# Layer norm, causal linear attention, ternary SiLU feed-forward gate and residual

A Trainium2 kernel in raw Bass for eight cores, and a series of changes to it. Each change is traced through the code, then its result is given.

The kernel runs four panels of 1024 rows, each in 160 steps: 32 V projections, 64 Q/K projections, then 64 alternating feed-forward and output projections. Every engine queue walks the same step list, and hand-written semaphores order the queues; the product groups rotate through three PSUM banks in the order of `TURN`. Attention slots trail the Q/K steps: `scores`, `outer` and `outputs` work on one half head at a time, while `state` carries the running sum. Three `big` buffers rotate between normalised input and V, and `xln` and `xn` reuse the bytes of the attention buffers. During the last two fifths of a panel the next panel's rows are loaded, normalised, transposed on the tensor engine and copied into `xbuf`.

## The inputs

The reference program's inputs, by name, type and shape, before any split over the cores:

~~~text
L0_attn_x: float32 [8, 4096, 2048]
L0_attn_Wq: float32 [2048, 2048]
L0_attn_bq: float32 [2048]
L0_attn_Wk: float32 [2048, 2048]
L0_attn_bk: float32 [2048]
L0_attn_Wv: float32 [2048, 2048]
L0_attn_bv: float32 [2048]
L0_attn_Wo: float32 [2048, 2048]
L0_attn_bo: float32 [2048]
L0_ffn_W: float32 [2048, 2048]
L0_ffn_ln_w: float32 [2048]
L0_ffn_ln_b: float32 [2048]
~~~

## The kernel

This version passes the check below.

~~~python
import numpy as np
import ml_dtypes
from contextlib import ExitStack
import concourse.bass as bass
import concourse.mybir as mybir
from concourse.bass_utils import run_bass_kernel_spmd
F32 = mybir.dt.float32
BF16 = mybir.dt.bfloat16
AF = mybir.ActivationFunctionType
ALU = mybir.AluOpType
AX = mybir.AxisListType.X
S = 4096
D = 2048
H = 16
T = 1024
NP = S // T
NT = D // 128
MT = T // 128
EPS_LN = 1e-5
EPS_AT = 1e-6
N_CORES = 8
NG = 160
QK0 = 32
FO0 = 96
NCHUNK = 20
LAST_SLOT = 69
NB = 3
VP = 258
VM = H // 2 * VP
HC = 129
SCALE_SLOT = 18
def tern_slot(hb):
    return 21 + 2 * hb
TERN_AT = {tern_slot(hb): hb for hb in range(32)}
C_AT = {tern_slot(8 * n + 7) + 2: n for n in range(4)}
B_AT = {tern_slot(8 * n + 7) + 3: n for n in range(4)}
def abs_step(a):
    return 16 + 2 * a if a < 8 else QK0 + 2 * (a - 8) + 1
ABS_AT = {abs_step(a): a for a in range(16)}
def ln_step(p, m):
    return 122 + 4 * m if p == 0 else 108 + 6 * m
LN_AT = [{ln_step(p, m): (p + 1) * MT + m for m in range(MT)} if p + 1 < NP else {}
         for p in range(NP)]
def x_step(p, m):
    return ln_step(p, m) - (5 if p == 0 else 6 if m == 0 else 10)
X_AT = [{x_step(p, m): (p + 1) * MT + m for m in range(MT)} if p + 1 < NP else {}
        for p in range(NP)]
def of_fo(i):
    n, m = divmod(i - FO0, 16)
    return n, m % 8, m >= 8
def turn_of_banks():
    turn = []
    for g in range(NP * NG):
        turn.append(("g", g))
        t = g - QK0
        if t == SCALE_SLOT:
            turn.append(("scale", 0))
        if t in C_AT:
            turn.append(("c", C_AT[t]))
        if t in B_AT:
            turn.append(("b", B_AT[t]))
    return turn
TURN = turn_of_banks()
PLACE = {what: k for k, what in enumerate(TURN)}
def v_ones_col(h):
    return h // 2 * VP + h % 2 * 129
def unit(p, h, s):
    return (p * H + h) * 2 + s
def slot_units(t):
    hh, r = divmod(t - 1, 4)
    def head(h, s):
        return (h, s) if 0 <= h < H else None
    if r == 0:
        return head(hh - 2, 1), head(hh - 1, 0), None
    if r == 1:
        return None, None, head(hh - 1, 0)
    if r == 2:
        return head(hh - 1, 0), head(hh - 1, 1), None
    return None, None, head(hh - 1, 1)
def build_nc():
    nc = bass.Bass("TRN2", target_bir_lowering=False, dynamic_dma_scratch_size=8192)
    x_in = nc.dram_tensor("x", [S, D], F32, kind="ExternalInput")
    y_out = nc.dram_tensor("y", [S, D], F32, kind="ExternalOutput")
    wv_in = nc.dram_tensor("w_v", [4, 128, 8192], F32, kind="ExternalInput")
    wqk_in = nc.dram_tensor("w_qk", [8, 128, 8192], F32, kind="ExternalInput")
    wo_in = nc.dram_tensor("w_o", [4, 128, 8192], F32, kind="ExternalInput")
    wf_in = nc.dram_tensor("w_f", [4, 128, 8192], F32, kind="ExternalInput")
    bq_in = nc.dram_tensor("b_q", [128, NT], F32, kind="ExternalInput")
    bk_in = nc.dram_tensor("b_k", [128, NT], F32, kind="ExternalInput")
    bv_in = nc.dram_tensor("b_v", [128, D], F32, kind="ExternalInput")
    bo_in = nc.dram_tensor("b_o", [128, D], F32, kind="ExternalInput")
    lnw_in = nc.dram_tensor("lnw", [128, NT], F32, kind="ExternalInput")
    lnb_in = nc.dram_tensor("lnb", [128, NT], F32, kind="ExternalInput")
    identb_in = nc.dram_tensor("identb", [128, 128], BF16, kind="ExternalInput")
    maskb_in = nc.dram_tensor("maskb", [128, 128], BF16, kind="ExternalInput")
    wscf = nc.dram_tensor("wscf", [4, 128, 8192], BF16, kind="Internal")
    with ExitStack() as ctx:
        e_ = ctx.enter_context
        def sb(name, shape, dt, cx=None):
            return (cx or ctx).enter_context(nc.sbuf_tensor(name, shape, dt))
        ring = [sb(f"ring{i}", [128, 8192], BF16) for i in range(3)]
        state = sb("state", [128, H * HC], F32)
        c_b = sb("c_b", [128, D], F32)
        sg = [sb(f"sg{i}", [128, 512], BF16) for i in range(8)]
        brow = [sb(f"brow{i}", [128, 512], F32) for i in range(2)]
        xy = [sb(f"xy{i}", [128, 512], F32) for i in range(4)]
        identb = sb("identb_s", [128, 128], BF16)
        maskb = sb("maskb_s", [128, 128], BF16)
        ones_b = sb("ones_b", [128, 128], BF16)
        ones_f = sb("ones_f", [128, 128], F32)
        bq = sb("bq", [128, NT], F32)
        bk = sb("bk", [128, NT], F32)
        lnw = sb("lnw_s", [128, NT], F32)
        lnb = sb("lnb_s", [128, NT], F32)
        zi = [sb(f"zi{i}", [128, 4], F32) for i in range(2)]
        lnb3 = sb("lnb3", [128, 3 * NT], BF16)
        lnr = sb("lnr", [128, 2 * NT], F32)
        bst = [sb(f"bst{i}", [128, 24], F32) for i in range(2)]
        mv = [sb(f"mv{i}", [128, 2], F32) for i in range(2)]
        lst = [sb(f"lst{i}", [128, 4], F32) for i in range(2)]
        r2 = sb("r2", [128, 2 * MT], F32)
        eps_ln = sb("eps_ln", [128, 1], F32)
        wstat = sb("wstat", [128, 16], F32)
        wsum = sb("wsum", [128, 1], F32)
        first_ln = sb("first_ln", [128, 1], F32)
        thr = sb("thr", [128, 2], F32)
        with ExitStack() as cx:
            ee = [sb(f"ee{i}", [128, 512], F32, cx) for i in range(2)]
            er = [sb(f"er{i}", [128, 512], F32, cx) for i in range(2)]
        with ExitStack() as cx:
            tf = [sb(f"tf{i}", [128, 512], F32, cx) for i in range(2)]
            to = [sb(f"to{i}", [128, 512], F32, cx) for i in range(2)]
            with ExitStack() as cy:
                qh = [sb(f"qh{i}", [128, T], BF16, cy) for i in range(2)]
                kh = [sb(f"kh{i}", [128, T], BF16, cy) for i in range(2)]
                ktok = [sb(f"ktok{i}", [128, 512], BF16, cy) for i in range(4)]
                am = [sb(f"am{i}", [128, 512], BF16, cy) for i in range(2)]
                otok = [sb(f"otok{i}", [128, 512], BF16, cy) for i in range(4)]
                ch = sb("ch", [128, 3 * HC], F32, cy)
                kvb = [sb(f"kvb{i}", [128, 4 * HC], BF16, cy) for i in range(2)]
                c3 = sb("c3", [128, 512], F32, cy)
            with ExitStack() as cy:
                xln = [sb(f"xln{i}", [128, D], F32, cy) for i in range(2)]
                xn = [sb(f"xn{i}", [128, D], BF16, cy) for i in range(2)]
                big = [sb(f"big{i}", [128, MT * VM], BF16, cy) for i in range(2)]
                with ExitStack() as cz:
                    stg = [sb(f"stg{i}", [128, D], F32, cz) for i in range(2)]
                    tern = [sb(f"tern{i}", [128, D], BF16, cz) for i in range(4)]
                with ExitStack() as cz:
                    wpr = [sb(f"wpr{i}", [128, 2 * D], BF16, cz) for i in range(2)]
                big.append(sb("big2", [128, MT * VM], BF16, cy))
                xfirst = xln + stg
        pj = [e_(nc.psum_tensor(f"pj{i}", [128, 512], F32)) for i in range(NB)]
        px = [e_(nc.psum_tensor(f"px{i}", [128, 512], F32)) for i in range(2)]
        pa = e_(nc.psum_tensor("pa", [128, 512], F32))
        po = e_(nc.psum_tensor("po", [128, 512], F32))
        pz = e_(nc.psum_tensor("pz", [128, 512], F32))
        pxt = [t.ap().bitcast(BF16) for t in px]
        ptr = pxt + [t.ap().bitcast(BF16) for t in (pa, po)]
        def sem(name):
            return e_(nc.semaphore(name))
        s_id = sem("id")
        s_ini = sem("ini")
        s_w = [[sem(f"w{i}_{j}") for j in range(4)] for i in range(3)]
        s_x = [sem(f"x{i}") for i in range(4)]
        s_xr = [sem(f"xr{i}") for i in range(4)]
        s_ys = [sem(f"ys{i}") for i in range(4)]
        s_br = [sem(f"br{i}") for i in range(2)]
        s_kt = [sem(f"kt{i}") for i in range(4)]
        s_ot = [sem(f"ot{i}") for i in range(4)]
        s_stg = [sem(f"stg{i}") for i in range(2)]
        s_wst = [sem(f"wst{i}") for i in range(2)]
        s_mm = sem("mm")
        s_scl = sem("scl")
        s_tr = sem("tr")
        s_cmm = sem("cmm")
        s_bmm = sem("bmm")
        s_a = sem("a")
        s_kv = sem("kv")
        s_out = sem("out")
        s_aseq = sem("aseq")
        s_evq = sem("evq")
        s_silu = sem("silu")
        s_abs = sem("abs")
        s_wp = sem("wp")
        s_xc = sem("xc")
        s_c3 = sem("c3")
        s_cb = sem("cb")
        s_s0 = sem("s0")
        s_s13 = sem("s13")
        s_r = sem("r")
        s_r2 = sem("r2")
        s_vseq = sem("vseq")
        s_vini = sem("vini")
        s_lnb = sem("lnb")
        s_kq = sem("kq")
        s_vev = sem("vev")
        s_fev = sem("fev")
        s_oev = sem("oev")
        s_yd = sem("yd")
        s_am = sem("am")
        s_ch = sem("ch")
        s_st = sem("st")
        s_nrm = sem("nrm")
        s_bn = sem("bn")
        s_xn = sem("xn")
        s_ter = sem("ter")
        s_wsum = sem("wsum")
        s_thr = sem("thr")
        INI_ALL = 5 * 16
        def xbuf(p):
            return big[(2 * p) % 3]
        def vbuf(p):
            return big[(2 * p + 1) % 3]
        def outs(p, h, s):
            return bass.AP(vbuf(p), s * 4 * VM + h * 128,
                           [[MT * VM, 128], [VM, 4], [1, 128]])
        def kv_out(u, j):
            if j < 3:
                return px[u % 2][:, j * HC:(j + 1) * HC]
            return pz[:, u % 2 * HC:(u % 2 + 1) * HC]
        def o_out(j):
            if j < 3:
                return po[:, j * HC:(j + 1) * HC]
            return pz[:, 2 * HC:3 * HC]
        def blocks(ap):
            return ap.rearrange("p (j c) -> p j c", c=128)
        block = e_(nc.Block())
        @block.sync
        def _(sync):
            def load_first(m):
                if m >= 4:
                    sync.wait_ge(s_xn, m - 3)
                sync.dma_start(out=xfirst[m % 4][:, :],
                               in_=x_in[m * 128:(m + 1) * 128, :]
                               ).then_inc(s_x[m % 4], 16)
            def load_x(g):
                if g % MT == 0:
                    sync.wait_ge(s_nrm, g // MT * 32)
                    for b in range(4):
                        sync.wait_ge(s_ot[b], 16 * 8 * (g // MT))
                sync.wait_ge(s_xn, g - 1)
                sync.dma_start(out=xln[g % 2][:, :],
                               in_=x_in[g * 128:(g + 1) * 128, :]
                               ).then_inc(s_x[g % 2], 16)
            def load_bias(p, e):
                k = p * 8 + e
                if 2 <= e < 6:
                    sync.wait_ge(s_vev, p * 32 + (e - 1) * 8)
                elif e >= 6:
                    sync.wait_ge(s_oev, p * 32 + (e - 5) * 8)
                elif p > 0:
                    sync.wait_ge(s_oev, (p - 1) * 32 + (e + 3) * 8)
                src = (bv_in, bo_in)[e // 4]
                n = e % 4
                sync.dma_start(
                    out=brow[k % 2][:, :],
                    in_=src[:, n * 512:(n + 1) * 512]
                    ).then_inc(s_br[k % 2], 16)
            def transpose_k(u, p, h, s):
                sync.wait_ge(s_kq, p * 64 + h * 4 + 2 + s + 1)
                if u >= 4:
                    sync.wait_ge(s_kv, u - 3)
                sync.dma_start_transpose(out=blocks(ktok[u % 4][:, :]),
                                         in_=kh[h % 2][:, s * 512:(s + 1) * 512]
                                         ).then_inc(s_kt[u % 4], 16)
            def transpose_out(u, p, h, s):
                sync.wait_ge(s_nrm, u + 1)
                sync.dma_start_transpose(out=outs(p, h, s), in_=otok[u % 4][:, :]
                                         ).then_inc(s_ot[u % 4], 16)
            def load_piece(k):
                n, q = divmod(k % 16, 4)
                if k < 2:
                    sync.wait_ge(s_xn, MT)
                elif k < 18:
                    sync.wait_ge(s_abs, k - 1)
                else:
                    sync.wait_ge(s_wst[k % 2], 16 * ((k - 16) // 2))
                sync.dma_start(out=stg[k % 2][:, :],
                               in_=wf_in[n, :, q * D:(q + 1) * D]
                               ).then_inc(s_stg[k % 2], 16)
            def store_piece(b):
                n, q = divmod(b, 4)
                sync.wait_ge(s_wp, 2 * b + 2)
                sync.dma_start(out=wscf[n, :, q * D:(q + 1) * D],
                               in_=wpr[b % 2][:, 0:D]
                               ).then_inc(s_wst[b % 2], 16)
            def ternary(i):
                t = i - QK0
                if i == 13:
                    sync.wait_ge(s_mm, 12)
                    load_piece(0)
                    load_piece(1)
                if i - 1 in ABS_AT:
                    load_piece(ABS_AT[i - 1] + 2)
                if t - 1 in TERN_AT and TERN_AT[t - 1] % 2 == 1:
                    store_piece(TERN_AT[t - 1] // 2)
                if t - 2 in TERN_AT and TERN_AT[t - 2] % 2 == 1:
                    b = TERN_AT[t - 2] // 2
                    if b < 14:
                        load_piece(b + 18)
            load_first(0)
            load_first(1)
            load_bias(0, 0)
            sync.wait_ge(s_w[0][1], 16)
            load_first(2)
            sync.wait_ge(s_w[0][2], 16)
            load_first(3)
            load_bias(0, 1)
            for m in range(4, MT):
                load_first(m)
            for p in range(NP):
                for i in range(NG):
                    if QK0 <= i <= QK0 + LAST_SLOT:
                        t = i - QK0
                        z = slot_units(t)[0]
                        if z:
                            transpose_out(unit(p, *z), p, *z)
                        if i < FO0 and t % 4 >= 2:
                            transpose_k(unit(p, t // 4, t % 2), p, t // 4, t % 2)
                    if p == 0:
                        ternary(i)
                    if i in (8, 16, 24, 32):
                        load_bias(p, i // 8 + 1)
                    if i < FO0:
                        continue
                    n, m, o = of_fo(i)
                    if i in X_AT[p]:
                        load_x(X_AT[p][i])
                    if o and m == 7:
                        if n < 2:
                            load_bias(p, 6 + n)
                        elif p + 1 < NP:
                            load_bias(p + 1, n - 2)
        @block.gpsimd
        def _(gpsimd):
            def load_chunk(c):
                p, ci = divmod(c, NCHUNK)
                sl = c % 3
                if c >= 3:
                    gpsimd.wait_ge(s_mm, 8 * (c - 2))
                if ci < 4:
                    src = wv_in[ci, :, :]
                elif ci < 12:
                    src = wqk_in[ci - 4, :, :]
                elif ci % 2 == 0:
                    n = (ci - 12) // 2
                    src = wscf[n, :, :]
                    if p == 0:
                        gpsimd.wait_ge(s_wst[0], 16 * (2 * n + 2))
                        gpsimd.wait_ge(s_wst[1], 16 * (2 * n + 2))
                else:
                    src = wo_in[(ci - 12) // 2, :, :]
                for j in range(4):
                    gpsimd.dma_start(out=ring[sl][:, j * D:(j + 1) * D],
                                     in_=src[:, j * D:(j + 1) * D]
                                     ).then_inc(s_w[sl][j], 16)
            def store_y(k):
                pn, m = divmod(k, 8)
                p, n = divmod(pn, 4)
                g = p * MT + m
                gpsimd.wait_ge(s_yd, k + 1)
                gpsimd.dma_start(
                    out=y_out[g * 128:(g + 1) * 128, n * 512:(n + 1) * 512],
                    in_=xy[k % 4][:, :]).then_inc(s_ys[k % 4], 16)
            load_chunk(0)
            gpsimd.wait_ge(s_xn, 5)
            load_chunk(1)
            gpsimd.wait_ge(s_mm, 6)
            load_chunk(2)
            for p in range(NP):
                for i in range(NG):
                    c = p * NCHUNK + (i + 1) // 8 + 2
                    if i % 8 == 7 and c < NP * NCHUNK:
                        load_chunk(c)
                    k = p * NG + i - 1
                    if k > FO0 and (k % NG == NG - 1 or i - 1 >= FO0):
                        n, m, o = of_fo(k % NG)
                        if o:
                            store_y((k // NG * 4 + n) * 8 + m)
            store_y(NP * 32 - 1)
            for i in range(4):
                gpsimd.wait_ge(s_ys[i], 16 * (NP * 32 // 4))
        @block.scalar
        def _(scalar):
            chain = 0
            def chained(i):
                nonlocal chain
                chain += 1
                i.then_inc(s_aseq, 1)
                scalar.wait_ge(s_aseq, chain)
            def ln_rs(g):
                i = g % 2
                p, m = divmod(g, MT)
                r2c = (p % 2) * MT + m
                scalar.wait_ge(s_bn, g + 1)
                chained(scalar.activation(lst[i][:, 0:1], mv[i][:, 1:2], AF.Ln,
                                          bias=eps_ln[:, :]))
                scalar.activation(lst[i][:, 1:2], lst[i][:, 0:1], AF.Exp, scale=-0.5
                                  ).then_inc(s_r, 1)
                chained(scalar.activation(lst[i][:, 2:3], lst[i][:, 0:1], AF.Exp,
                                          scale=-1.0))
                chained(scalar.activation(lst[i][:, 3:4], mv[i][:, 1:2], AF.Ln,
                                          bias=eps_ln[:, :], scale=lst[i][:, 2:3]))
                scalar.activation(r2[:, r2c:r2c + 1], lst[i][:, 3:4], AF.Exp,
                                  scale=-0.5).then_inc(s_r2, 1)
            def evict_qk(p, t):
                h, r = divmod(t, 4)
                j = p * 64 + t
                b = (bq, bk)[r // 2]
                scalar.wait_ge(s_mm, p * NG + QK0 + t + 1)
                bank = pj[PLACE["g", p * NG + QK0 + t] % NB]
                if j >= 2:
                    scalar.wait_ge(s_kq, j - 1)
                if p > 0 and t < 2:
                    scalar.wait_ge(s_yd, p * 32)
                scalar.activation(ee[j % 2][:, :], bank[:, :], AF.Exp,
                                  bias=b[:, h:h + 1])
                scalar.activation(er[j % 2][:, :], bank[:, :], AF.Relu,
                                  bias=b[:, h:h + 1]).then_inc(s_evq, 1)
            def state_first(u, h):
                if u % 2 == 1:
                    scalar.wait_ge(s_st, u)
                elif u >= 32:
                    scalar.wait_ge(s_st, u - 30)
                if u >= 2:
                    scalar.wait_ge(s_out, u - 1)
                scalar.copy(kvb[u % 2][:, 0:HC], state[:, h * HC:(h + 1) * HC]
                            ).then_inc(s_s0, 1)
            def state_rest(u):
                scalar.wait_ge(s_ch, u + 1)
                scalar.copy(kvb[u % 2][:, HC:4 * HC], ch[:, :]).then_inc(s_s13, 1)
            def attention(p, t):
                _, a, kv = slot_units(t)
                if a:
                    state_first(unit(p, *a), a[0])
                if kv:
                    state_rest(unit(p, *kv))
            def silu(p, n, m):
                j = (p * 4 + n) * 8 + m
                scalar.wait_ge(s_fev, j + 1)
                if j >= 8:
                    scalar.wait_ge(s_yd, j - 7)
                scalar.activation(sg[m][:, :], tf[j % 2][:, :], AF.Silu
                                  ).then_inc(s_silu, 1)
            def abs_piece(a):
                scalar.wait_ge(s_stg[a % 2], 16 * (a // 2 + 1))
                scalar.activation(stg[a % 2][:, :], stg[a % 2][:, :], AF.Abs,
                                  accum_out=wstat[:, a:a + 1]).then_inc(s_abs, 1)
            def weigh_piece(hb):
                b = hb // 2
                scalar.wait_ge(s_ter, hb + 1)
                for i in range(2):
                    c0 = (hb % 2) * 1024 + i * 512
                    k = (2 * hb + i) % 16
                    last = scalar.activation(
                        wpr[b % 2][:, c0:c0 + 512],
                        tern[b % 4][:, c0:c0 + 512], AF.Copy, scale=lnw[:, k:k + 1])
                last.then_inc(s_wp, 1)
            def ternary(i):
                t = i - QK0
                if i in ABS_AT:
                    abs_piece(ABS_AT[i])
                if t - 1 in TERN_AT:
                    weigh_piece(TERN_AT[t - 1])
                if t in C_AT:
                    n = C_AT[t]
                    scalar.wait_ge(s_cmm, n + 1)
                    if n > 0:
                        scalar.wait_ge(s_bmm, n)
                    scalar.copy(c3[0:3, :], pj[PLACE["c", n] % NB][0:3, :]
                                ).then_inc(s_c3, 1)
                if t in B_AT:
                    n = B_AT[t]
                    scalar.wait_ge(s_bmm, n + 1)
                    scalar.copy(c_b[:, n * 512:(n + 1) * 512],
                                pj[PLACE["b", n] % NB][:, :]).then_inc(s_cb, 1)
            def load_xr(p, n, m):
                k = (p * 4 + n) * 8 + m
                if k >= 4:
                    scalar.wait_ge(s_ys[k % 4], 16 * (k // 4))
                g = p * MT + m
                scalar.dma_start(out=xy[k % 4][:, :],
                               in_=x_in[g * 128:(g + 1) * 128, n * 512:(n + 1) * 512]
                               ).then_inc(s_xr[k % 4], 16)
            def copy_x(m):
                p = m // MT
                for half in range(2):
                    scalar.wait_ge(s_tr, 2 * m + half + 1)
                    last = scalar.copy(
                        xbuf(p)[:, 0:NT * T].rearrange("p (i t) -> p i t", t=T)[
                            :, half * 8:half * 8 + 8,
                            m % MT * 128:(m % MT + 1) * 128],
                        blocks(ptr[(2 * m + half) % 4][:, :]))
                last.then_inc(s_xc, 1)
            scalar.dma_start(out=identb[:, :], in_=identb_in[:, :]).then_inc(s_id, 16)
            scalar.dma_start(out=maskb[:, :], in_=maskb_in[:, :]).then_inc(s_ini, 16)
            scalar.dma_start(out=bq[:, :], in_=bq_in[:, :]).then_inc(s_ini, 16)
            scalar.dma_start(out=bk[:, :], in_=bk_in[:, :]).then_inc(s_ini, 16)
            scalar.dma_start(out=lnw[:, :], in_=lnw_in[:, :]).then_inc(s_ini, 16)
            scalar.dma_start(out=lnb[:, :], in_=lnb_in[:, :]).then_inc(s_ini, 16)
            scalar.wait_ge(s_vini, 1)
            scalar.activation(first_ln[:, :], eps_ln[:, :], AF.Ln)
            ln_rs(0)
            for m in range(MT):
                copy_x(m)
                if m <= 2:
                    ln_rs(m + 1)
                if 2 <= m < MT - 2:
                    ln_rs(m + 2)
            scalar.wait_ge(s_ini, INI_ALL)
            for p in range(NP):
                for i in range(NG):
                    t = i - QK0
                    if QK0 <= i < FO0:
                        evict_qk(p, t)
                    if 0 <= t <= LAST_SLOT:
                        attention(p, t)
                    if i >= FO0:
                        n, m, o = of_fo(i)
                        if not o:
                            silu(p, n, m)
                    if p == 0:
                        ternary(i)
                    if i in LN_AT[p]:
                        ln_rs(LN_AT[p][i])
                    if i - 3 in LN_AT[p]:
                        copy_x(LN_AT[p][i - 3])
                    if i >= FO0:
                        if not o and m < 4:
                            load_xr(p, n, m)
                        if o and 2 <= m < 6:
                            load_xr(p, n, m + 2)
        @block.vector
        def _(vector):
            chain = 0
            def chained(i):
                nonlocal chain
                chain += 1
                i.then_inc(s_vseq, 1)
                vector.wait_ge(s_vseq, chain)
            def ln_stats(g):
                i = g % 2
                if g < MT:
                    xs = xfirst[g % 4]
                    vector.wait_ge(s_x[g % 4], 16 * (g // 4 + 1))
                else:
                    xs = xln[i]
                    vector.wait_ge(s_x[i], 16 * (2 + (g - MT) // 2 + 1))
                for j in range(4):
                    last = vector.bn_stats(bst[i][:, j * 6:(j + 1) * 6],
                                           xs[:, j * 512:(j + 1) * 512])
                chained(last)
                if g >= 2:
                    vector.wait_ge(s_r2, g - 1)
                vector.bn_aggr(mv[i][:, :], bst[i][:, :]).then_inc(s_bn, 1)
            def ln_apply(g):
                i = g % 2
                xs = xfirst[g % 4] if g < MT else xln[i]
                vector.wait_ge(s_r, g + 1)
                if g == MT:
                    vector.wait_ge(s_cb, 4)
                if g >= 2:
                    vector.wait_ge(s_tr, 2 * (g - 1))
                vector.tensor_scalar(xn[i][:, :], xs[:, :], mv[i][:, 0:1],
                                     lst[i][:, 1:2], ALU.subtract, ALU.mult
                                     ).then_inc(s_xn, 1)
            def evict_v(p, n, m):
                k = p * 8 + n
                vector.wait_ge(s_mm, p * NG + n * 8 + m + 1)
                if m == 0:
                    vector.wait_ge(s_br[k % 2], 16 * (k // 2 + 1))
                dst = bass.AP(vbuf(p), m * VM + n * 2 * VP,
                              [[MT * VM, 128], [VP, 2], [130, 2], [1, 128]])
                def heads(ap):
                    return ap.rearrange("p (a b c) -> p a b c", b=2, c=128)
                vector.tensor_tensor(dst, heads(pj[PLACE["g", p * NG + n * 8 + m] % NB][:, :]),
                                     heads(brow[k % 2][:, :]), ALU.add).then_inc(s_vev, 1)
            def ones_v(p):
                vector.wait_ge(s_mm, p * NG + 1)
                vector.memset(bass.AP(vbuf(p), 128,
                                      [[MT * VM, 128], [VM, MT], [VP, H // 2], [1, 2]]), 1.0)
            def finish_qk(p, t):
                h, r = divmod(t, 4)
                s = r % 2
                u = unit(p, h, s)
                j = p * 64 + t
                dst = (qh, kh)[r // 2][h % 2]
                vector.wait_ge(s_evq, j + 1)
                if u >= 4:
                    vector.wait_ge(s_out if r < 2 else s_kv, u - 3)
                vector.scalar_tensor_tensor(
                    dst[:, s * 512:(s + 1) * 512], ee[j % 2][:, :], 1.0,
                    er[j % 2][:, :], ALU.min, ALU.add).then_inc(s_kq, 1)
            def mask(u):
                vector.wait_ge(s_a, u + 1)
                if u >= 2:
                    vector.wait_ge(s_out, u - 1)
                vector.tensor_tensor(
                    blocks(am[u % 2][:, :]), blocks(pa[:, :]),
                    maskb[:, :].unsqueeze(1).broadcast_to([128, 4, 128]),
                    ALU.mult).then_inc(s_am, 1)
            def states(u, h):
                st = state[:, h * HC:(h + 1) * HC]
                vector.wait_ge(s_kv, u + 1)
                if u > 0:
                    vector.wait_ge(s_s13, u)
                    vector.wait_ge(s_st, u)
                chained(vector.tensor_tensor(ch[:, 0:HC], st, kv_out(u, 0), ALU.add))
                chained(vector.tensor_tensor(ch[:, HC:2 * HC], ch[:, 0:HC],
                                             kv_out(u, 1), ALU.add))
                vector.tensor_tensor(ch[:, 2 * HC:3 * HC], ch[:, HC:2 * HC],
                                     kv_out(u, 2), ALU.add).then_inc(s_ch, 1)
                vector.wait_ge(s_ch, u + 1)
                vector.wait_ge(s_s0, u + 1)
                vector.tensor_tensor(st, ch[:, 2 * HC:3 * HC], kv_out(u, 3), ALU.add
                                     ).then_inc(s_st, 1)
            def normalise(u, h):
                zc, vc = (128, 0) if h % 2 == 0 else (0, 1)
                first = po[:, 0:3 * HC].rearrange("p (j c) -> p j c", c=HC)
                z, r = zi[0], zi[1]
                vector.wait_ge(s_out, u + 1)
                vector.tensor_scalar(z[:, 0:3], first[:, :, zc], EPS_AT, None, ALU.add)
                chained(vector.tensor_scalar(z[:, 3:4], o_out(3)[:, zc:zc + 1], EPS_AT,
                                             None, ALU.add))
                chained(vector.reciprocal(r[:, :], z[:, :]))
                if u >= 4:
                    vector.wait_ge(s_ot[u % 4], 16 * (u // 4))
                vector.tensor_tensor(
                    blocks(otok[u % 4][:, 0:384]), first[:, :, vc:vc + 128],
                    r[:, 0:3].unsqueeze(2).broadcast_to([128, 3, 128]), ALU.mult)
                vector.tensor_scalar(otok[u % 4][:, 384:512], o_out(3)[:, vc:vc + 128],
                                     r[:, 3:4], None, ALU.mult).then_inc(s_nrm, 1)
            def attention(p, t):
                z, a, kv = slot_units(t)
                if z:
                    normalise(unit(p, *z), z[0])
                if a:
                    mask(unit(p, *a))
                if kv:
                    states(unit(p, *kv), kv[0])
            def split_lnb():
                part = lnb3[:, :].rearrange("p (i c) -> p i c", c=3)
                rest = [lnr[:, 0:NT], lnr[:, NT:2 * NT]]
                chained(vector.tensor_copy(part[:, :, 0], lnb[:, :]))
                chained(vector.tensor_tensor(rest[0], lnb[:, :], part[:, :, 0],
                                             ALU.subtract))
                chained(vector.tensor_copy(part[:, :, 1], rest[0]))
                chained(vector.tensor_tensor(rest[1], rest[0], part[:, :, 1],
                                             ALU.subtract))
                vector.tensor_copy(part[:, :, 2], rest[1]).then_inc(s_lnb, 1)
            def threshold():
                vector.wait_ge(s_abs, 16)
                vector.reduce_sum(wsum[:, :], wstat[:, :], axis=AX).then_inc(s_wsum, 1)
            def threshold_out():
                tot = pj[PLACE["scale", 0] % NB]
                vector.wait_ge(s_scl, 1)
                vector.tensor_scalar(thr[:, 0:1], tot[:, 0:1], 0.5 / (D * D), None,
                                     ALU.mult)
                vector.tensor_scalar(thr[:, 1:2], tot[:, 0:1], -0.5 / (D * D), None,
                                     ALU.mult).then_inc(s_thr, 1)
            def ternary(hb):
                b = hb // 2
                k = 16 + b
                c0 = (hb % 2) * 1024
                t = tern[b % 4][:, c0:c0 + 1024]
                w = stg[k % 2][:, c0:c0 + 1024]
                vector.wait_ge(s_stg[k % 2], 16 * (k // 2 + 1))
                vector.wait_ge(s_thr, 1)
                if b >= 4:
                    vector.wait_ge(s_cmm, b // 4)
                    vector.wait_ge(s_wp, hb - 7)
                chained(vector.tensor_scalar(t, w, thr[:, 1:2], None, ALU.is_lt))
                vector.scalar_tensor_tensor(t, w, thr[:, 0:1], t, ALU.is_gt,
                                            ALU.subtract).then_inc(s_ter, 1)
            def evict_f(p, n, m):
                j = (p * 4 + n) * 8 + m
                i = FO0 + n * 16 + m
                vector.wait_ge(s_mm, p * NG + i + 1)
                if j >= 2:
                    vector.wait_ge(s_silu, j - 1)
                if p == 0 and m == 0:
                    vector.wait_ge(s_cb, n + 1)
                if n == 0 and m == 0:
                    vector.wait_ge(s_r2, (p + 1) * MT)
                r2c = (p % 2) * MT + m
                vector.scalar_tensor_tensor(
                    tf[j % 2][:, :], pj[PLACE["g", p * NG + i] % NB][:, :], r2[:, r2c:r2c + 1],
                    c_b[:, n * 512:(n + 1) * 512], ALU.mult, ALU.add
                    ).then_inc(s_fev, 1)
            def evict_o(p, n, m):
                j = (p * 4 + n) * 8 + m
                i = FO0 + n * 16 + 8 + m
                k = p * 8 + 4 + n
                vector.wait_ge(s_mm, p * NG + i + 1)
                if m == 0:
                    vector.wait_ge(s_br[k % 2], 16 * (k // 2 + 1))
                if j >= 2:
                    vector.wait_ge(s_yd, j - 1)
                vector.tensor_tensor(to[j % 2][:, :],
                                     pj[PLACE["g", p * NG + i] % NB][:, :],
                                     brow[k % 2][:, :], ALU.add).then_inc(s_oev, 1)
                vector.wait_ge(s_oev, j + 1)
                vector.wait_ge(s_silu, j + 1)
                chained(vector.tensor_tensor(to[j % 2][:, :], to[j % 2][:, :],
                                             sg[m][:, :], ALU.mult))
                vector.wait_ge(s_xr[j % 4], 16 * (j // 4 + 1))
                vector.tensor_tensor(xy[j % 4][:, :], to[j % 2][:, :], xy[j % 4][:, :],
                                     ALU.add).then_inc(s_yd, 1)
            vector.memset(eps_ln[:, :], EPS_LN)
            vector.memset(ones_b[:, :], 1.0)
            vector.memset(ones_f[:, :], 1.0)
            vector.memset(state[:, :], 0.0).then_inc(s_vini, 1)
            ln_stats(0)
            ln_apply(0)
            ln_stats(1)
            ln_apply(1)
            ln_stats(2)
            ln_apply(2)
            ln_stats(3)
            for p in range(NP):
                for i in range(NG):
                    t = i - QK0
                    if p == 0 and i + 4 < MT:
                        ln_stats(i + 4)
                    if p == 0 and i + 3 < MT:
                        ln_apply(i + 3)
                    if p == 0 and i == QK0:
                        vector.wait_ge(s_ini, INI_ALL)
                        split_lnb()
                    if i == 0:
                        ones_v(p)
                    if i < QK0:
                        evict_v(p, i // 8, i % 8)
                    if 0 <= t <= LAST_SLOT:
                        attention(p, t)
                    if QK0 <= i < FO0:
                        finish_qk(p, t)
                    if i >= FO0:
                        n, m, o = of_fo(i)
                        if o:
                            evict_o(p, n, m)
                        else:
                            evict_f(p, n, m)
                    if p == 0:
                        if t == SCALE_SLOT - 1:
                            threshold()
                        if t == SCALE_SLOT:
                            threshold_out()
                        if t in TERN_AT:
                            ternary(TERN_AT[t])
                    if i in LN_AT[p]:
                        ln_stats(LN_AT[p][i])
                    if i - 1 in LN_AT[p]:
                        ln_apply(LN_AT[p][i - 1])
        @block.tensor
        def _(tensor):
            def take_bank(what):
                k = PLACE[what]
                if k >= NB:
                    kind, n = TURN[k - NB]
                    if kind == "scale":
                        tensor.wait_ge(s_thr, 1)
                    elif kind == "c":
                        tensor.wait_ge(s_c3, n + 1)
                    elif kind == "b":
                        tensor.wait_ge(s_cb, n + 1)
                    else:
                        p, i = divmod(n, NG)
                        if i < QK0:
                            tensor.wait_ge(s_vev, p * 32 + i + 1)
                        elif i < FO0:
                            tensor.wait_ge(s_evq, p * 64 + i - QK0 + 1)
                        elif (i - FO0) % 16 < 8:
                            tensor.wait_ge(
                                s_fev, p * 32 + (i - FO0) // 16 * 8 + i % 8 + 1)
                        else:
                            tensor.wait_ge(
                                s_oev, p * 32 + (i - FO0) // 16 * 8 + i % 8 + 1)
                return pj[k % NB]
            def wait_chunk(c, j):
                tensor.wait_ge(s_w[c % 3][j], 16 * (c // 3 + 1))
            def rows(p, i, c, src, m):
                bank = take_bank(("g", p * NG + i))
                for k in range(NT):
                    if p == 0 and i + 1 < MT and k == (8 if i == 0 else 4):
                        transpose_x(i + 1)
                    if i % 8 == 0 and k % 4 == 0:
                        wait_chunk(c, k // 4)
                    last = tensor.matmul(
                        bank[:, :], src(k, m), ring[c % 3][:, k * 512:(k + 1) * 512],
                        start=(k == 0), stop=(k == NT - 1))
                last.then_inc(s_mm, 1)
            def columns(p, h, r, c):
                bank = take_bank(("g", p * NG + QK0 + h * 4 + r))
                x = xbuf(p)
                base = (r // 2) * 4096 + (h % 2) * 128
                tok = (r % 2) * 512
                for k in range(NT):
                    if h % 2 == 0 and r % 2 == 0 and k % 8 == 0:
                        wait_chunk(c, r + k // 8)
                    last = tensor.matmul(
                        bank[:, :],
                        ring[c % 3][:, base + k * 256:base + k * 256 + 128],
                        x[:, k * T + tok:k * T + tok + 512],
                        start=(k == 0), stop=(k == NT - 1))
                last.then_inc(s_mm, 1)
            def scores(u, p, h, s):
                q, k = qh[h % 2], kh[h % 2]
                tensor.wait_ge(s_kq, p * 64 + h * 4 + 2 + s + 1)
                if u > 0:
                    tensor.wait_ge(s_am, u)
                for j in range(4):
                    c0 = s * 512 + j * 128
                    last = tensor.matmul(pa[:, j * 128:(j + 1) * 128],
                                         k[:, c0:c0 + 128], q[:, c0:c0 + 128],
                                         start=True, stop=True)
                last.then_inc(s_a, 1)
            def outer(u, p, h, s):
                tensor.wait_ge(s_kt[u % 4], 16 * (u // 4 + 1))
                if u >= 2:
                    tensor.wait_ge(s_st, u - 1)
                if u > 0:
                    tensor.wait_ge(s_nrm, u)
                for j in range(4):
                    v0 = (s * 4 + j) * VM + v_ones_col(h)
                    last = tensor.matmul(kv_out(u, j),
                                         ktok[u % 4][:, j * 128:(j + 1) * 128],
                                         vbuf(p)[:, v0:v0 + HC],
                                         start=True, stop=True)
                last.then_inc(s_kv, 1)
            def outputs(u, p, h, s):
                q = qh[h % 2]
                tensor.wait_ge(s_am, u + 1)
                tensor.wait_ge(s_s0, u + 1)
                tensor.wait_ge(s_s13, u + 1)
                tensor.wait_ge(s_st, u + 1)
                for j in range(4):
                    c0 = s * 512 + j * 128
                    v0 = (s * 4 + j) * VM + v_ones_col(h)
                    tensor.matmul(o_out(j), q[:, c0:c0 + 128],
                                  kvb[u % 2][:, j * HC:(j + 1) * HC],
                                  start=True, stop=False)
                    last = tensor.matmul(o_out(j), am[u % 2][:, j * 128:(j + 1) * 128],
                                         vbuf(p)[:, v0:v0 + HC],
                                         start=False, stop=True)
                last.then_inc(s_out, 1)
            def attention(p, t):
                z, a, kv = slot_units(t)
                if z:
                    outputs(unit(p, *z), p, *z)
                if a:
                    scores(unit(p, *a), p, *a)
                if kv:
                    outer(unit(p, *kv), p, *kv)
            def ternary(t):
                if t == SCALE_SLOT:
                    bank = take_bank(("scale", 0))
                    tensor.wait_ge(s_wsum, 1)
                    tensor.matmul(bank[:, 0:1], ones_f[:, :], wsum[:, :],
                                  start=True, stop=True).then_inc(s_scl, 1)
                if t in C_AT:
                    n = C_AT[t]
                    bank = take_bank(("c", n))
                    tensor.wait_ge(s_ter, 8 * n + 8)
                    tensor.wait_ge(s_lnb, 1)
                    for k in range(NT):
                        c0 = (k % 4) * 512
                        last = tensor.matmul(bank[0:3, :], lnb3[:, k * 3:(k + 1) * 3],
                                             tern[k // 4][:, c0:c0 + 512],
                                             start=(k == 0), stop=(k == NT - 1))
                    last.then_inc(s_cmm, 1)
                if t in B_AT:
                    n = B_AT[t]
                    bank = take_bank(("b", n))
                    tensor.wait_ge(s_c3, n + 1)
                    tensor.matmul(bank[:, :], ones_f[0:3, :], c3[0:3, :],
                                  start=True, stop=True).then_inc(s_bmm, 1)
            def transpose_x(m):
                tensor.wait_ge(s_xn, m + 1)
                if m >= 2:
                    tensor.wait_ge(s_xc, m - 1)
                for half in range(2):
                    bank = ptr[(2 * m + half) % 4]
                    for k in range(8):
                        c0 = (half * 8 + k) * 128
                        last = tensor.transpose(bank[:, k * 128:(k + 1) * 128],
                                                xn[m % 2][:, c0:c0 + 128],
                                                identb[:, :])
                    last.then_inc(s_tr, 1)
            tensor.wait_ge(s_vini, 1)
            tensor.wait_ge(s_id, 16)
            transpose_x(0)
            for p in range(NP):
                def xtile(k, m):
                    c0 = k * T + m * 128
                    return xbuf(p)[:, c0:c0 + 128]
                def otile(k, m):
                    c0 = m * VM + k * 128
                    return vbuf(p)[:, c0:c0 + 128]
                for i in range(NG):
                    t = i - QK0
                    c = p * NCHUNK + i // 8
                    if i < MT:
                        if p == 0:
                            tensor.wait_ge(s_xc, i + 1)
                        else:
                            tensor.wait_ge(s_xc, p * MT + i + 1)
                    if i == QK0 + 4:
                        tensor.wait_ge(s_vev, (p + 1) * 32)
                    if i == FO0 + 8:
                        tensor.wait_ge(s_ot[0], 16 * 8 * (p + 1))
                        tensor.wait_ge(s_ot[2], 16 * 8 * (p + 1))
                    if i == FO0 + 12:
                        tensor.wait_ge(s_ot[1], 16 * 8 * (p + 1))
                        tensor.wait_ge(s_ot[3], 16 * 8 * (p + 1))
                    if i < QK0:
                        rows(p, i, c, xtile, i % 8)
                    elif i < FO0:
                        columns(p, t // 4, t % 4, c)
                    elif of_fo(i)[2]:
                        rows(p, i, c, otile, i % 8)
                    else:
                        rows(p, i, c, xtile, i % 8)
                    if 0 <= t <= LAST_SLOT:
                        attention(p, t)
                    if p == 0:
                        ternary(t)
                    if i - 3 in LN_AT[p]:
                        transpose_x(LN_AT[p][i - 3])
    return nc
_NC_CACHE = {}
def _get_nc():
    if "nc" not in _NC_CACHE:
        _NC_CACHE["nc"] = build_nc()
    return _NC_CACHE["nc"]
def kernel(L0_attn_x, L0_attn_Wq, L0_attn_bq, L0_attn_Wk, L0_attn_bk,
           L0_attn_Wv, L0_attn_bv, L0_attn_Wo, L0_attn_bo,
           L0_ffn_W, L0_ffn_ln_w, L0_ffn_ln_b):
    nc = _get_nc()
    x = np.ascontiguousarray(np.asarray(L0_attn_x, dtype=np.float32))
    def colmajor16(v):
        return np.ascontiguousarray(
            np.asarray(v, dtype=np.float32).reshape(NT, 128).T)
    def tiles(w, width):
        w = np.asarray(w, dtype=np.float32).reshape(NT, 128, D // width, width)
        return np.ascontiguousarray(w.transpose(2, 1, 0, 3)).reshape(
            D // width, 128, NT * width)
    def row(v):
        return np.ascontiguousarray(np.tile(
            np.asarray(v, dtype=np.float32).reshape(1, D), (128, 1)))
    common = {
        "w_v": tiles(L0_attn_Wv, 512),
        "w_qk": np.ascontiguousarray(np.concatenate(
            [tiles(L0_attn_Wq, 256), tiles(L0_attn_Wk, 256)], axis=2)),
        "w_o": tiles(L0_attn_Wo, 512),
        "w_f": tiles(L0_ffn_W, 512),
        "b_q": colmajor16(L0_attn_bq),
        "b_k": colmajor16(L0_attn_bk),
        "b_v": row(L0_attn_bv),
        "b_o": row(L0_attn_bo),
        "lnw": colmajor16(L0_ffn_ln_w),
        "lnb": colmajor16(L0_ffn_ln_b),
        "identb": np.eye(128, dtype=ml_dtypes.bfloat16),
        "maskb": np.triu(np.ones((128, 128), dtype=ml_dtypes.bfloat16)),
    }
    in_maps = []
    for b in range(N_CORES):
        m = dict(common)
        m["x"] = np.ascontiguousarray(x[b])
        in_maps.append(m)
    res = run_bass_kernel_spmd(nc, in_maps, core_ids=list(range(N_CORES)))
    out = np.stack([res.results[b]["y"] for b in range(N_CORES)], axis=0)
    return out
~~~

## The check

Each version is built for the chip and then run in the instruction-level simulator with its race detector on. The run must end, and the outputs must be finite and agree with the reference within bounds. A version can fail by a data race (a PSUM bank conflict among them), a semaphore race, a deadlock, NaN or inf, wrong values, a read of memory that it has not written, or a refusal by the build. The simulator fills memory that was never written with NaN and refuses most reads of bytes that still belong to an earlier tile.

## Change 1, to the kernel above

~~~diff
--- before.py
+++ after.py
@@ -23,7 +23,7 @@
 QK0 = 32
 FO0 = 96
 NCHUNK = 20
-LAST_SLOT = 69
+LAST_SLOT = 68
 NB = 3
 VP = 258
 VM = H // 2 * VP
@@ -41,10 +41,6 @@
     return 122 + 4 * m if p == 0 else 108 + 6 * m
 LN_AT = [{ln_step(p, m): (p + 1) * MT + m for m in range(MT)} if p + 1 < NP else {}
          for p in range(NP)]
-def x_step(p, m):
-    return ln_step(p, m) - (5 if p == 0 else 6 if m == 0 else 10)
-X_AT = [{x_step(p, m): (p + 1) * MT + m for m in range(MT)} if p + 1 < NP else {}
-        for p in range(NP)]
 def of_fo(i):
     n, m = divmod(i - FO0, 16)
     return n, m % 8, m >= 8
@@ -67,7 +63,7 @@
 def unit(p, h, s):
     return (p * H + h) * 2 + s
 def slot_units(t):
-    hh, r = divmod(t - 1, 4)
+    hh, r = divmod(t, 4)
     def head(h, s):
         return (h, s) if 0 <= h < H else None
     if r == 0:
@@ -163,6 +159,7 @@
         s_ini = sem("ini")
         s_w = [[sem(f"w{i}_{j}") for j in range(4)] for i in range(3)]
         s_x = [sem(f"x{i}") for i in range(4)]
+        s_xt = [sem(f"xt{i}") for i in range(2)]
         s_xr = [sem(f"xr{i}") for i in range(4)]
         s_ys = [sem(f"ys{i}") for i in range(4)]
         s_br = [sem(f"br{i}") for i in range(2)]
@@ -243,6 +240,15 @@
                 sync.dma_start(out=xln[g % 2][:, :],
                                in_=x_in[g * 128:(g + 1) * 128, :]
                                ).then_inc(s_x[g % 2], 16)
+            def transpose_x(g):
+                p, m = divmod(g, MT)
+                if m == 0:
+                    sync.wait_ge(s_mm, (p - 1) * NG)
+                sync.wait_ge(s_xn, g + 1)
+                sync.dma_start_transpose(
+                    out=xbuf(p)[:, 0:NT * T].rearrange(
+                        "p (i t) -> p i t", t=T)[:, :, m * 128:(m + 1) * 128],
+                    in_=xn[g % 2][:, :]).then_inc(s_xt[g % 2], 16)
             def load_bias(p, e):
                 k = p * 8 + e
                 if 2 <= e < 6:
@@ -325,8 +331,11 @@
                     if i < FO0:
                         continue
                     n, m, o = of_fo(i)
-                    if i in X_AT[p]:
-                        load_x(X_AT[p][i])
+                    ahead = 5 if p == 0 else 10
+                    if i + ahead in LN_AT[p]:
+                        load_x(LN_AT[p][i + ahead])
+                    if i - 2 in LN_AT[p] and p > 0:
+                        transpose_x(LN_AT[p][i - 2])
                     if o and m == 7:
                         if n < 2:
                             load_bias(p, 6 + n)
@@ -524,7 +533,7 @@
                         ternary(i)
                     if i in LN_AT[p]:
                         ln_rs(LN_AT[p][i])
-                    if i - 3 in LN_AT[p]:
+                    if i - 3 in LN_AT[p] and p == 0:
                         copy_x(LN_AT[p][i - 3])
                     if i >= FO0:
                         if not o and m < 4:
@@ -560,8 +569,10 @@
                 vector.wait_ge(s_r, g + 1)
                 if g == MT:
                     vector.wait_ge(s_cb, 4)
-                if g >= 2:
+                if 2 <= g < 2 * MT + 2:
                     vector.wait_ge(s_tr, 2 * (g - 1))
+                elif g >= 2 * MT + 2:
+                    vector.wait_ge(s_xt[i], 16 * ((g - 2 * MT) // 2))
                 vector.tensor_scalar(xn[i][:, :], xs[:, :], mv[i][:, 0:1],
                                      lst[i][:, 1:2], ALU.subtract, ALU.mult
                                      ).then_inc(s_xn, 1)
@@ -904,8 +915,11 @@
                     if i < MT:
                         if p == 0:
                             tensor.wait_ge(s_xc, i + 1)
+                        elif p == 1:
+                            tensor.wait_ge(s_xc, MT + i + 1)
                         else:
-                            tensor.wait_ge(s_xc, p * MT + i + 1)
+                            g = (p - 2) * MT + i
+                            tensor.wait_ge(s_xt[g % 2], 16 * (g // 2 + 1))
                     if i == QK0 + 4:
                         tensor.wait_ge(s_vev, (p + 1) * 32)
                     if i == FO0 + 8:
@@ -926,8 +940,8 @@
                         attention(p, t)
                     if p == 0:
                         ternary(t)
-                    if i - 3 in LN_AT[p]:
-                        transpose_x(LN_AT[p][i - 3])
+                        if i - 3 in LN_AT[p]:
+                            transpose_x(LN_AT[p][i - 3])
     return nc
 _NC_CACHE = {}
 def _get_nc():
~~~

The change runs the attention slots one step earlier, replaces the `transpose_x`/`copy_x` path for panels two and three by DMA transposes counted on `s_xt`, and issues `load_x` by a fixed lead. Two things are to be checked: whether the sync queue issues every `transpose_out` that `load_x` awaits on `s_ot` before that wait, and whether all readers of `xbuf(p)`'s storage have finished when `transpose_x` writes it.

With `divmod(t, 4)`, `slot_units` gives `head(15, 1)` as `z` at t = 68, so sync issues a panel's last `transpose_out` at step 100. In panel one that is unit 63, the sixteenth transpose counted on `s_ot[3]`. `LN_AT[1]` begins at step 108 and `ahead` is 10, so `load_x(16)` stands at step 98. Its `s_nrm` wait for 64 is met by `normalise` on the vector queue. It then asks 16 * 8 * 2 = 256 of every `s_ot[b]`. Units up to 62 are issued, which fills `s_ot[0]` to `s_ot[2]`; `s_ot[3]` has fifteen transposes, one short. The missing one comes two steps later on this same queue.

`xbuf(2)` is `big[1]`, formerly `vbuf(0)`. `transpose_x(16)` awaits `s_mm` at 160, raised by panel zero's last `otile` group, so that place is ordered; the call, at step 110, lies behind the blocked wait.

The tensor queue runs on to `i == FO0 + 12`, where it asks the same 256 of `s_ot[3]`. The vector queue then lacks `s_mm`, scalar and gpsimd lack the vector queue, and nothing moves.

Verdict: it deadlocks.

Result: the version deadlocked.

~~~text
DeadlockException: Deadlock detected!
simulate(): machine quiescent with 5 timeline(s) still parked — deadlock:
  Core 0: SP waits for an instruction of its own.
  Core 0: SP is stuck at I-522 (EventSemaphore, just before kernel.py:240): ot3 (Sem137) is 240 and must be >= 256. SP I-526 (DmaTransposeAnt, kernel.py:275) would add 16, but comes 4 instructions after this wait, on the same engine; 16 more instructions would add to it.
  Core 0: PL is stuck at I-1213 (EventSemaphore, just before kernel.py:372): yd (Sem169) is 36 and must be >= 37. DVE I-7250 (TensorTensor, kernel.py:719) would add 1, but comes 8 instructions after I-7242, where DVE is stuck; 91 more instructions would add to it.
[cut]
~~~

## Change 2, to the kernel above

~~~diff
--- before.py
+++ after.py
@@ -38,11 +38,20 @@
     return 16 + 2 * a if a < 8 else QK0 + 2 * (a - 8) + 1
 ABS_AT = {abs_step(a): a for a in range(16)}
 def ln_step(p, m):
-    return 122 + 4 * m if p == 0 else 108 + 6 * m
+    if p == 0:
+        return 122 + 4 * m
+    return 5 + 6 * m if m < 4 else 108 + 12 * (m - 4)
 LN_AT = [{ln_step(p, m): (p + 1) * MT + m for m in range(MT)} if p + 1 < NP else {}
          for p in range(NP)]
+def by_dma(g):
+    return g >= 2 * MT and g % MT < 4
+def nth(g):
+    if g < 2 * MT:
+        return g
+    p, m = divmod(g, MT)
+    return (p - 2) * 4 + m if m < 4 else 2 * MT + (p - 2) * 4 + m - 4
 def x_step(p, m):
-    return ln_step(p, m) - (5 if p == 0 else 6 if m == 0 else 10)
+    return ln_step(p, m) - (5 if p == 0 or m < 4 else 6 if m == 4 else 10)
 X_AT = [{x_step(p, m): (p + 1) * MT + m for m in range(MT)} if p + 1 < NP else {}
         for p in range(NP)]
 def of_fo(i):
@@ -163,6 +172,7 @@
         s_ini = sem("ini")
         s_w = [[sem(f"w{i}_{j}") for j in range(4)] for i in range(3)]
         s_x = [sem(f"x{i}") for i in range(4)]
+        s_xt = [sem(f"xt{i}") for i in range(2)]
         s_xr = [sem(f"xr{i}") for i in range(4)]
         s_ys = [sem(f"ys{i}") for i in range(4)]
         s_br = [sem(f"br{i}") for i in range(2)]
@@ -235,14 +245,24 @@
                                in_=x_in[m * 128:(m + 1) * 128, :]
                                ).then_inc(s_x[m % 4], 16)
             def load_x(g):
-                if g % MT == 0:
-                    sync.wait_ge(s_nrm, g // MT * 32)
+                p, m = divmod(g, MT)
+                if m == (0 if p == 1 else 4):
+                    sync.wait_ge(s_nrm, p * 32)
                     for b in range(4):
-                        sync.wait_ge(s_ot[b], 16 * 8 * (g // MT))
+                        sync.wait_ge(s_ot[b], 16 * 8 * p)
                 sync.wait_ge(s_xn, g - 1)
                 sync.dma_start(out=xln[g % 2][:, :],
                                in_=x_in[g * 128:(g + 1) * 128, :]
                                ).then_inc(s_x[g % 2], 16)
+            def transpose_x(g):
+                p, m = divmod(g, MT)
+                if m == 0:
+                    sync.wait_ge(s_mm, (p - 1) * NG)
+                sync.wait_ge(s_xn, g + 1)
+                sync.dma_start_transpose(
+                    out=xbuf(p)[:, 0:NT * T].rearrange(
+                        "p (i t) -> p i t", t=T)[:, :, m * 128:(m + 1) * 128],
+                    in_=xn[g % 2][:, :]).then_inc(s_xt[nth(g) % 2], 16)
             def load_bias(p, e):
                 k = p * 8 + e
                 if 2 <= e < 6:
@@ -322,11 +342,13 @@
                         ternary(i)
                     if i in (8, 16, 24, 32):
                         load_bias(p, i // 8 + 1)
+                    if i in X_AT[p]:
+                        load_x(X_AT[p][i])
+                    if i - 2 in LN_AT[p] and by_dma(LN_AT[p][i - 2]):
+                        transpose_x(LN_AT[p][i - 2])
                     if i < FO0:
                         continue
                     n, m, o = of_fo(i)
-                    if i in X_AT[p]:
-                        load_x(X_AT[p][i])
                     if o and m == 7:
                         if n < 2:
                             load_bias(p, 6 + n)
@@ -485,13 +507,14 @@
                                ).then_inc(s_xr[k % 4], 16)
             def copy_x(m):
                 p = m // MT
+                q = nth(m)
                 for half in range(2):
-                    scalar.wait_ge(s_tr, 2 * m + half + 1)
+                    scalar.wait_ge(s_tr, 2 * q + half + 1)
                     last = scalar.copy(
                         xbuf(p)[:, 0:NT * T].rearrange("p (i t) -> p i t", t=T)[
                             :, half * 8:half * 8 + 8,
                             m % MT * 128:(m % MT + 1) * 128],
-                        blocks(ptr[(2 * m + half) % 4][:, :]))
+                        blocks(ptr[(2 * q + half) % 4][:, :]))
                 last.then_inc(s_xc, 1)
             scalar.dma_start(out=identb[:, :], in_=identb_in[:, :]).then_inc(s_id, 16)
             scalar.dma_start(out=maskb[:, :], in_=maskb_in[:, :]).then_inc(s_ini, 16)
@@ -524,7 +547,7 @@
                         ternary(i)
                     if i in LN_AT[p]:
                         ln_rs(LN_AT[p][i])
-                    if i - 3 in LN_AT[p]:
+                    if i - 3 in LN_AT[p] and not by_dma(LN_AT[p][i - 3]):
                         copy_x(LN_AT[p][i - 3])
                     if i >= FO0:
                         if not o and m < 4:
@@ -561,7 +584,11 @@
                 if g == MT:
                     vector.wait_ge(s_cb, 4)
                 if g >= 2:
-                    vector.wait_ge(s_tr, 2 * (g - 1))
+                    k = nth(g - 2)
+                    if by_dma(g - 2):
+                        vector.wait_ge(s_xt[k % 2], 16 * (k // 2 + 1))
+                    else:
+                        vector.wait_ge(s_tr, 2 * (k + 1))
                 vector.tensor_scalar(xn[i][:, :], xs[:, :], mv[i][:, 0:1],
                                      lst[i][:, 1:2], ALU.subtract, ALU.mult
                                      ).then_inc(s_xn, 1)
@@ -732,6 +759,9 @@
                         ones_v(p)
                     if i < QK0:
                         evict_v(p, i // 8, i % 8)
+                    if t == 0 and 0 < p < NP - 1:
+                        for b in range(2):
+                            vector.wait_ge(s_xt[b], 16 * ((p - 1) * 4 + 2))
                     if 0 <= t <= LAST_SLOT:
                         attention(p, t)
                     if QK0 <= i < FO0:
@@ -905,7 +935,11 @@
                         if p == 0:
                             tensor.wait_ge(s_xc, i + 1)
                         else:
-                            tensor.wait_ge(s_xc, p * MT + i + 1)
+                            k = nth(p * MT + i)
+                            if by_dma(p * MT + i):
+                                tensor.wait_ge(s_xt[k % 2], 16 * (k // 2 + 1))
+                            else:
+                                tensor.wait_ge(s_xc, k + 1)
                     if i == QK0 + 4:
                         tensor.wait_ge(s_vev, (p + 1) * 32)
                     if i == FO0 + 8:
@@ -926,7 +960,7 @@
                         attention(p, t)
                     if p == 0:
                         ternary(t)
-                    if i - 3 in LN_AT[p]:
+                    if i - 3 in LN_AT[p] and not by_dma(LN_AT[p][i - 3]):
                         transpose_x(LN_AT[p][i - 3])
     return nc
 _NC_CACHE = {}
~~~

The change moves the first four layer-norm tiles of panels two and three into the preceding panel's V steps, transposes them by DMA on `s_xt`, and renumbers tiles with `nth`. Two things are to be checked: whether `xln` and the attention buffers sharing its bytes are never live together, and whether the `transpose_x` calls issued before each `t == 0` raise `s_xt` to the count awaited there.

`xln` and `xn` lie on the bytes of `qh` through `c3`. In panel one, tiles 16 to 19 are loaded at steps 0, 6, 12 and 18, and the last is transposed at step 25; `finish_qk` first writes `qh` at step 32. Tile 20 is loaded at step 102, behind the `s_nrm` and `s_ot` waits, and the last slot is step 101. These lifetimes stay apart.

At panel one's `t == 0`, four transposes have put 32 on each `s_xt`, the count awaited. At panel two's, eight give 64 against 16 * (4 + 2) = 96. That is a fault, but an earlier one stops panel one.

At step 111 of panel one the tensor queue enters `transpose_x(20)`, whose line `tensor.wait_ge(s_xc, m - 1)` asks for 19. Tiles 16 to 19 went by DMA, so `copy_x` has run for sixteen tiles and `s_xc` is 16. The next increment belongs to `copy_x(20)`: with `q` = 16 it first awaits 33 on `s_tr`. Sixteen transposed tiles gave 32, and the next increment stands behind the tensor queue's own wait. The two queues block each other.

Verdict: it deadlocks.

Result: the version deadlocked.

~~~text
DeadlockException: Deadlock detected!
simulate(): machine quiescent with 5 timeline(s) still parked — deadlock:
  Core 0: PE waits for ACT, ACT waits for PE.
  Core 0: PE is stuck at I-17300 (EventSemaphore, just before kernel.py:917): xc (Sem155) is 16 and must be >= 19. ACT I-3021 (TensorCopy, kernel.py:513) would add 1, but comes 3 instructions after I-3018, where ACT is stuck; 7 more instructions would add to it.
  Core 0: ACT is stuck at I-3018 (EventSemaphore, just before kernel.py:513): tr (Sem144) is 32 and must be >= 33. PE I-17308 (Matmult, kernel.py:917) would add 1, but comes 8 instructions after I-17300, where PE is stuck; 15 more instructions would add to it.
[cut]
~~~

## Change 3, to the kernel above

~~~diff
--- before.py
+++ after.py
@@ -23,7 +23,7 @@
 QK0 = 32
 FO0 = 96
 NCHUNK = 20
-LAST_SLOT = 69
+LAST_SLOT = 68
 NB = 3
 VP = 258
 VM = H // 2 * VP
@@ -67,7 +67,7 @@
 def unit(p, h, s):
     return (p * H + h) * 2 + s
 def slot_units(t):
-    hh, r = divmod(t - 1, 4)
+    hh, r = divmod(t, 4)
     def head(h, s):
         return (h, s) if 0 <= h < H else None
     if r == 0:
@@ -163,6 +163,7 @@
         s_ini = sem("ini")
         s_w = [[sem(f"w{i}_{j}") for j in range(4)] for i in range(3)]
         s_x = [sem(f"x{i}") for i in range(4)]
+        s_xt = [sem(f"xt{i}") for i in range(2)]
         s_xr = [sem(f"xr{i}") for i in range(4)]
         s_ys = [sem(f"ys{i}") for i in range(4)]
         s_br = [sem(f"br{i}") for i in range(2)]
@@ -243,6 +244,15 @@
                 sync.dma_start(out=xln[g % 2][:, :],
                                in_=x_in[g * 128:(g + 1) * 128, :]
                                ).then_inc(s_x[g % 2], 16)
+            def transpose_x(g):
+                p, m = divmod(g, MT)
+                if m == 0:
+                    sync.wait_ge(s_mm, (p - 1) * NG)
+                sync.wait_ge(s_xn, g + 1)
+                sync.dma_start_transpose(
+                    out=xbuf(p)[:, 0:NT * T].rearrange(
+                        "p (i t) -> p i t", t=T)[:, :, m * 128:(m + 1) * 128],
+                    in_=xn[g % 2][:, :]).then_inc(s_xt[g % 2], 16)
             def load_bias(p, e):
                 k = p * 8 + e
                 if 2 <= e < 6:
@@ -327,6 +337,8 @@
                     n, m, o = of_fo(i)
                     if i in X_AT[p]:
                         load_x(X_AT[p][i])
+                    if i - 2 in LN_AT[p] and p > 0:
+                        transpose_x(LN_AT[p][i - 2])
                     if o and m == 7:
                         if n < 2:
                             load_bias(p, 6 + n)
@@ -524,7 +536,7 @@
                         ternary(i)
                     if i in LN_AT[p]:
                         ln_rs(LN_AT[p][i])
-                    if i - 3 in LN_AT[p]:
+                    if i - 3 in LN_AT[p] and p == 0:
                         copy_x(LN_AT[p][i - 3])
                     if i >= FO0:
                         if not o and m < 4:
@@ -560,8 +572,10 @@
                 vector.wait_ge(s_r, g + 1)
                 if g == MT:
                     vector.wait_ge(s_cb, 4)
-                if g >= 2:
+                if 2 <= g < 2 * MT + 2:
                     vector.wait_ge(s_tr, 2 * (g - 1))
+                elif g >= 2 * MT + 2:
+                    vector.wait_ge(s_xt[i], 16 * ((g - 2 * MT) // 2))
                 vector.tensor_scalar(xn[i][:, :], xs[:, :], mv[i][:, 0:1],
                                      lst[i][:, 1:2], ALU.subtract, ALU.mult
                                      ).then_inc(s_xn, 1)
@@ -904,8 +918,11 @@
                     if i < MT:
                         if p == 0:
                             tensor.wait_ge(s_xc, i + 1)
+                        elif p == 1:
+                            tensor.wait_ge(s_xc, MT + i + 1)
                         else:
-                            tensor.wait_ge(s_xc, p * MT + i + 1)
+                            g = (p - 2) * MT + i
+                            tensor.wait_ge(s_xt[g % 2], 16 * (g // 2 + 1))
                     if i == QK0 + 4:
                         tensor.wait_ge(s_vev, (p + 1) * 32)
                     if i == FO0 + 8:
@@ -926,8 +943,8 @@
                         attention(p, t)
                     if p == 0:
                         ternary(t)
-                    if i - 3 in LN_AT[p]:
-                        transpose_x(LN_AT[p][i - 3])
+                        if i - 3 in LN_AT[p]:
+                            transpose_x(LN_AT[p][i - 3])
     return nc
 _NC_CACHE = {}
 def _get_nc():
~~~

The change runs the attention slots one step earlier and replaces the tensor-engine transposes and `copy_x` for panels two and three by sync-queue DMA transposes counted on `s_xt`. Two things are to be checked: whether each unit that `slot_units` hands out finds its producers earlier in every queue, and whether the `big` buffer behind `xbuf(p)` has no reader left when `transpose_x` writes it.

With `divmod(t, 4)`, unit (h, s) gets `scores` at t = 4h + 4 + 2s, `outer` one step later and `outputs` one after that. Its `finish_qk` and `transpose_k` for the keys stand at 4h + 2 + s. `mask` and `state_first` share the scores step, `states` and `state_rest` the outer step, so `outputs` awaits only earlier work. `finish_qk` overwrites head h - 2's queries at 4h + s, and those were consumed at 4h - 2 + 2s. V is first read at t = 5, after the `s_vev` wait at `QK0 + 4`. The last `outputs` is t = 68, step 100; `load_x(16)` follows at step 102. Every producer comes first.

`xbuf(2)` is `big[1]`, formerly `vbuf(0)`; `xbuf(3)` is `big[0]`, formerly `vbuf(1)`. `transpose_x` awaits `s_mm` at 160 or 320 for its first tile, and seven tiles follow on that queue. The old panel's last `otile` group raises that count, and the Trainium skill's TensorE page states that matmuls complete in program order, so the `outer` and `outputs` reads are finished too. Panel one computes in `big[2]` and `big[0]`, panel two in `big[1]` and `big[2]`, so no new reader appears. From tile 18 on, `ln_apply` awaits the `s_xt` count of tile g - 2 before it rewrites `xn`, and the tensor queue awaits each tile's `s_xt` count before the group that first reads that tile.

Verdict: it passes the check.

Result: the version passed the check.

## Change 4, on top of change 3

~~~diff
--- before.py
+++ after.py
@@ -23,7 +23,7 @@
 QK0 = 32
 FO0 = 96
 NCHUNK = 20
-LAST_SLOT = 68
+LAST_SLOT = 69
 NB = 3
 VP = 258
 VM = H // 2 * VP
@@ -67,7 +67,7 @@
 def unit(p, h, s):
     return (p * H + h) * 2 + s
 def slot_units(t):
-    hh, r = divmod(t, 4)
+    hh, r = divmod(t - 1, 4)
     def head(h, s):
         return (h, s) if 0 <= h < H else None
     if r == 0:
~~~

The change moves every attention slot one step later by using `t - 1` in `slot_units` and raises `LAST_SLOT` to 69, leaving the DMA transposes of `xn` as they are. Two things are to be checked: whether the last `transpose_out` of a panel precedes the `load_x` that awaits it on `s_ot`, and whether `transpose_x` has finished reading `xn` before attention buffers reuse those bytes.

With `t - 1`, `slot_units` gives `head(15, 1)` as `z` at t = 69, and `LAST_SLOT` admits that slot, so a panel's last `transpose_out` is issued at step 101. `x_step` puts the `load_x` with the `s_ot` waits at step 117 in panel zero and 102 in panels one and two. All eight transposes per `s_ot[b]` are therefore queued ahead of the wait. The last `s_nrm` they need comes from step 101's `outputs` and `normalise`, and the tensor queue's own `s_ot` waits stand at steps 104 and 108. The order holds.

`xn` shares bytes with `otok[2]`, `otok[3]`, `ch`, `kvb` and `c3`, the last used in panel zero only. Each `transpose_x` adds 16 on its tile's parity, four per parity and panel. In panel two the tensor queue awaits 64 on both `s_xt` by steps 6 and 7, in panel three 128, before the groups that raise `s_mm`. `evict_v` from step 7 on and `evict_qk` await those or later groups, so the vector and scalar queues are ordered behind every transpose. `state_first` writes `kvb` from step 37, `states` writes `ch` from 38, and `normalise` writes `otok` from 39. All reads of `xn` have finished by then.

Verdict: it passes the check.

Result: the version passed the check.
